# A change to a kernel

A Trainium2 kernel in raw Bass. Each change is traced through the code before it is run; then its result is given, and at the end why.

## The inputs

The reference program's inputs, by name, type and shape:

~~~text
L0_attn_hidden_states: float32 [4, 256, 512]
L0_attn_Wqkv: float32 [512, 544]
L0_attn_Wo: float32 [512, 512]
L0_ffn_qweight_gu: uint32 [64, 2752]
L0_ffn_qzeros_gu: uint32 [4, 344]
L0_ffn_scales_gu: float32 [4, 2752]
L0_ffn_g_idx_gu: int32 [512]
L0_ffn_qweight_down: uint32 [172, 512]
L0_ffn_qzeros_down: uint32 [10, 64]
L0_ffn_scales_down: float32 [10, 512]
L0_ffn_g_idx_down: int32 [1376]
~~~

## The kernel

This version passes the check below. Parts that the changes do not touch are left out, as marked.

~~~python
from contextlib import ExitStack
import numpy as np
import concourse.bass as bass
from concourse import mybir
F32 = mybir.dt.float32
F32R = mybir.dt.float32r
I32 = mybir.dt.int32
U8 = mybir.dt.uint8
BF16 = mybir.dt.bfloat16
ALU = mybir.AluOpType
ACT = mybir.ActivationFunctionType
AX_X = mybir.AxisListType.X
P = 128
EPS = 1e-5
STEP = 32
def alibi_slopes(n):
    cp2 = 2 ** int(np.floor(np.log2(n)))
    base = 2.0 ** (-2.0 ** (-(np.log2(cp2) - 3)))
    return [float(np.float32(v)) for v in base ** np.arange(1, n + 1, dtype=np.float64)]
class Steps:
    def __init__(self, eng, sem, base=0):
        self.eng, self.sem, self.base, self.n = eng, sem, base, 0
    def did(self, ins):
        ins.then_inc(self.sem, 1)
        self.n += 1
    def wait(self):
        self.eng.wait_ge(self.sem, self.base + self.n)
def macaron_block(nc, x_in, w_qkv, w_o, qw_gu, qz_gu, sc_gu, gi_gu, qw_d, qz_d, sc_d, gi_d, out):
    B, S, D = x_in.shape
    T = B * S
    HD = (w_qkv.shape[1] - D) // 2
    NH = D // HD
    F = qw_d.shape[0] * 8
    G_GU, G_D = sc_gu.shape[0], sc_d.shape[0]
    TT = T // P
    KT = D // P
    NJ = (F + P - 1) // P
    HALF = 4 * P
    NHALF = T // HALF
    SEC = (0, 3, 7, NJ)
    SECW = (SEC[1] * P, (SEC[2] - SEC[1]) * P, F - SEC[2] * P)
    NO = NH // 8
    NU = 3 * NO
    NS = NH // 2
    ROWS1 = list(range(SEC[1], NJ)) + list(range(SEC[1]))
    SLOPES = alibi_slopes(NH)
    WPR = F // 8
    assert (D, HD, S, TT % 4, NHALF) == (512, 16, 2 * P, 0, 2)
    def jw(j):
        return min(P, F - j * P)
    x_tiles = x_in.rearrange("b (t p) d -> (b t) p d", p=P)
    out_tiles = out.rearrange("b (t p) d -> (b t) p d", p=P)
    spill = [None] + [nc.dram_tensor(f"gate_up_part{n}", (P, 2 * KT * 2 * SECW[n]), F32, kind="Internal").ap()
                      for n in (1, 2)]
    s_rows = [nc.dram_tensor(f"scale_rows{n}", (G_GU, 2 * w), F32, kind="Internal").ap()
              for n, w in enumerate(SECW)]
    z_rows = [nc.dram_tensor(f"zero_rows{n}", (G_GU, 2 * w // 4), F32, kind="Internal").ap()
              for n, w in enumerate(SECW)]
    q_rows = nc.dram_tensor("q_rows", (B, 2, P, KT * S), F32, kind="Internal").ap()
    slope_rows = nc.dram_tensor("slope_rows", (2, HD, NS * S), F32, kind="Internal").ap()
    d_rows = nc.dram_tensor("down_rows", (G_D, D + D // 4), F32, kind="Internal").ap()
    at = [(nc.sbuf_base + 255) // 256 * 256]
    def place(name, shape, dt, size):
        t = nc.alloc_sbuf_tensor_at(name, shape, dt, offset=at[0])
        n = int(np.prod(shape[1:])) * size
        at[0] += (n + 63) // 64 * 64
        return t
# ... lines 68 to 96 left out
    zs = [place(f"zs{n}", [P, KT, 2, w], U8, 1) for n, w in enumerate(SECW)]
# ... lines 98 to 127 left out
    two = place("two", [P, 2, S], F32R, 4)
    far_at = tail_at + 2 * KT * 2 * SECW[1] * 4
    assert at[0] <= far_at
    at[0] = far_at
# ... lines 132 to 143 left out
    with ctx:
        bank = [ctx.enter_context(nc.psum_tensor(f"bank{n}", [P, 512], F32)) for n in range(6)]
        wide = ctx.enter_context(nc.psum_tensor("bank6_7", [P, 1024], F32))
        bank += [wide[:, 0:512], wide[:, 512:1024]]
        acc = bank[0:4]
        gate_ps, up_ps = bank[4], bank[5]
        def sem(name):
            return ctx.enter_context(nc.semaphore(name))
        x_in_s = [sem(f"x_loaded{n}") for n in range(5)]
        z_in = sem("gate_up_zeros_loaded")
        zd_in = sem("down_zeros_loaded")
        gi_in = sem("gate_up_groups_loaded")
        gi_d_in = sem("down_groups_loaded")
# ... lines 157 to 160 left out
        aw_in = sem("attn_weights_loaded")
        consts = sem("consts_ready")
        pool_step = sem("pool_step")
        dve_step = sem("dve_step")
        z_unpacked = [sem(f"zeros_unpacked{n}") for n in range(3)]
        z_bytes = [sem(f"zeros_as_bytes{n}") for n in range(3)]
        s_ok = [sem(f"scale_rows_in_dram{n}") for n in range(3)]
        z_ok = [sem(f"zero_rows_in_dram{n}") for n in range(3)]
        d_rows_ok = sem("down_rows_in_dram")
        gathered = [sem(f"rows_gathered{n}") for n in range(3)]
        d_gathered = [sem(f"down_rows_gathered{j}") for j in range(NJ)]
        low4_ok = sem("nibble_mask_ready")
        gu_w = sem("gate_up_weight")
        gu_hi = sem("gate_up_hi_ready")
        gu_lo = sem("gate_up_lo_ready")
        d_w = sem("down_weight")
        d_hi = sem("down_hi_ready")
        d_lo = sem("down_lo_ready")
        spilled = sem("tail_spilled")
        refilled = [sem(f"tile{j}_refilled") for j in range(SEC[1], NJ)]
        xn_ok = sem("xn_ready")
        tr_ok = sem("xn_transposed")
        xt_hi = sem("xt_hi_ready")
        xt_lo = sem("xt_lo_ready")
        gate_ok = sem("gate_done")
# ... lines 186 to 234 left out
        def tile_no(kind, s, t):
            return {"ffn": 4 * s + t + (8 if s >= 2 else 0), "attn": 8 + 2 * s + t}[kind]
        def jt(s, p):
            return ROWS1[p] if s == 1 else p
        def score_units(b, n):
            first = 2 + n if b == 1 else 4 * n // 3
            count = 1 + (n == 8) if b == 1 else 1 + (n % 3 == 2)
            return [] if b >= B or n > 8 else range(first, first + count)
        def ln_bank(b, t):
            return bank[6 + t] if b == 0 else (bank[7 - t] if b == 1 else bank[t])
        def kv_bank(b):
            return bank[6 + b] if b < 2 else bank[0]
        def q_bank(b, h):
            return bank[6 + h] if b == 0 else (bank[7 - h] if b == 1 else bank[1 - h])
        def out_bank(b, t):
            return bank[6 + t] if b == B - 1 else (bank[1 - t] if b == 0 else bank[t])
        def normed(b):
            return xa if b == B - 1 else at_t[:, b % 2, :, :]
        def section(j):
            n = 0 if j < SEC[1] else (1 if j < SEC[2] else 2)
            return n, slice((j - SEC[n]) * P, (j - SEC[n]) * P + jw(j))
        def w_gu(part, kt, gu, j):
            n, cols = section(j)
            return w_sec[n][:, part, kt, gu, cols]
        def gu_weights(part, j):
            n, cols = section(j)
            return w_sec[n][:, part, :, :, cols]
        def gu_product(j):
            return wide[:, 0:8 * jw(j)].rearrange("p (k g n) -> p k g n", k=KT, g=2)
        def d_weights(part, j):
            return w_d[0:jw(j), j, part, :]
        def tr_bank(s, t):
            return bank[t] if s == 0 else bank[6 + t % 2]
        @block.sync
        def _(sp):
            def load_raw(j):
                if j >= 3:
                    sp.wait_ge(gu_w, j - 2)
                for e in range(2):
                    src = bass.AP(qw_gu.tensor, j * P, [[2 * F, D // 8], [F, 2], [1, jw(j)]])
                    dst = raw[64 * e:64 * e + 64, j % 3, 0:2 * jw(j)].rearrange("p (g n) -> p g n", g=2)
                    sp.dma_start(dst, src).then_inc(raw_in[j % 3], 16)
            def load_raw_d(j):
                if j >= 2:
                    sp.wait_ge(d_w, j - 1)
                src = bass.AP(qw_d.tensor, j * (P // 8) * D, [[D, jw(j) // 8], [0, 8], [1, D]])
                sp.dma_start(raw_d[0:jw(j), j % 2, :], src).then_inc(raw_d_in[j % 2], 16)
            for t in range(4):
                sp.dma_start(x[:, t, :], x_tiles[t]).then_inc(x_in_s[t], 16)
            sp.wait_ge(z_bytes[0], 1)
            z_near = z8[0:2 * G_GU, 0:SECW[0]].bitcast(F32)
            sp.dma_start(z_rows[0].rearrange("r (g n) -> (r g) n", g=2), z_near).then_inc(z_ok[0], 16)
            load_raw(0)
# ... lines 288 to 291 left out
            for n in (1, 2):
                cols = z8[0:2 * G_GU, SEC[n] * P:SEC[n] * P + SECW[n]].bitcast(F32)
                sp.dma_start(z_rows[n].rearrange("r (g n) -> (r g) n", g=2), cols).then_inc(z_ok[n], 16)
            sp.wait_ge(z_bytes[2], 1)
            sp.dma_start(d_rows[:, D:D + D // 4], z8[32:32 + G_D, 0:D].bitcast(F32)).then_inc(d_rows_ok, 16)
            load_raw_d(1)
            for j in range(3, NJ + 1):
                if j < NJ:
                    load_raw(j)
                load_raw_d(j - 1)
                if j == 4:
                    for t in range(4, TT):
                        sp.dma_start(x[:, t, :], x_tiles[t]).then_inc(x_in_s[4], 16)
            sp.wait_ge(d_lo, NJ)
            sp.wait_ge(gu_lo, NJ)
            qkv_rows = w_qkv.rearrange("(k p) n -> p k n", p=P)
            sp.dma_start(wqkv[:, :, 0:D], qkv_rows[:, :, 0:D]).then_inc(aw_in, 16)
            sp.dma_start(wqkv[:, :, D + 8 * HD:D + 9 * HD], qkv_rows[:, :, D + HD:D + 2 * HD])\
                .then_inc(aw_in, 16)
            for c in (0, 2, 3, 4, 6, 7):
                cols = slice(D + c * HD, D + (c + 1) * HD)
                sp.dma_start(wqkv[:, :, cols], qkv_rows[:, :, D:D + HD]).then_inc(aw_in, 16)
            wo_rows = w_o.rearrange("(m o r) n -> m r o n", m=4, o=NO)
            for m in range(4):
                sp.dma_start(wo[32 * m:32 * m + 32, :, :], wo_rows[m]).then_inc(aw_in, 16)
            for n in (1, 2):
                part = w_sec[n][:, :, :, :, :].bitcast(F32).rearrange("p a k g n -> p (a k g n)")
# ... lines 319 to 330 left out
            def constant_rows(b):
                dst = qp[b][:, :, :].bitcast(F32).rearrange("p h q -> p (h q)")
                for s in range(2):
                    sp.dma_start(dst[64 * s + 16:64 * s + 32, :], slope_rows[s]).then_inc(q_in[b], 16)
            def q_to_dram(b, h):
                sp.wait_ge(a_qhi, 2 * b + h + 1)
                sp.wait_ge(a_qlo, 2 * b + h + 1)
                for part in range(2):
                    sp.dma_start(q_rows[b, part, :, 2 * h * S:2 * (h + 1) * S],
                                 qst[:, part, 2 * h:2 * h + 2, :].bitcast(F32).rearrange("p m q -> p (m q)"))\
                        .then_inc(q_out[b], 16)
            def q_to_rows(b, h):
                sp.wait_ge(q_out[b], 64 if b == 1 else 32 * (h + 1))
                dst = qp[b][:, :, :].bitcast(F32).rearrange("p (o m) q -> p o (m q)", o=NO)
                for s in range(2):
                    for row0, part in ((0, 0), (32, 1), (48, 0)):
                        src = bass.AP(q_rows.tensor, ((2 * b + part) * P + HD * s) * KT * S + 2 * h * S,
                                      [[KT * S, HD], [2 * HD * KT * S, NO], [1, 2 * S]])
                        rows = dst[64 * s + row0:64 * s + row0 + HD, :, 2 * h * S:2 * (h + 1) * S]
                        sp.dma_start(rows, src).then_inc(q_in[b], 16)
# ... lines 351 to 385 left out
        def _(pool):
# ... lines 387 to 397 left out
            nc.gpsimd.affine_select(out=swap[:, :], in_=swap[:, :], compare_op=ALU.is_ge, fill=-1e30,
                                    base=0, pattern=[[-1, P]], channel_multiplier=1).then_inc(causal_f, 1)
            def groups(cols, count):
                g, neg = gidx[:, cols], gneg[:, cols]
                st.did(nc.gpsimd.tensor_scalar(neg, g, 0.0, float(count), ALU.is_lt, ALU.mult))
                st.wait()
                st.did(nc.gpsimd.tensor_tensor(g, neg, g, ALU.add))
                st.wait()
                st.did(nc.gpsimd.tensor_scalar(g, g, float(count - 1), 0.0, ALU.min, ALU.max))
            def group_of(col):
                return bass.IndirectOffsetOnAxis(ap=gidx[:, col:col + 1], axis=0)
            def gather_scales(n, kt):
                s = w_sec[n][:, 0, kt, :, :].rearrange("p g n -> p (g n)").bitcast(F32)
                nc.gpsimd.indirect_dma_start(s, None, s_rows[n], group_of(kt)).then_inc(gathered[n], 16)
            def gather_zeros(n, kt):
                z = zs[n][:, kt, :, :].rearrange("p g n -> p (g n)").bitcast(F32)
                nc.gpsimd.indirect_dma_start(z, None, z_rows[n], group_of(kt)).then_inc(gathered[n], 16)
            def gather_down(j):
                row = bass.IndirectOffsetOnAxis(ap=gidx[0:jw(j), KT + j:KT + j + 1], axis=0)
                dst = w_d[0:jw(j), j, :, :].rearrange("p a n -> p (a n)")[:, 0:D + D // 4].bitcast(F32)
                nc.gpsimd.indirect_dma_start(dst, None, d_rows, row).then_inc(d_gathered[j], 16)
            pool.wait_ge(gi_sel, 2)
            groups(slice(0, KT), G_GU)
            st.wait()
            pool.wait_ge(s_ok[0], 16)
            for kt in range(KT):
                gather_scales(0, kt)
            pool.wait_ge(z_ok[0], 16)
            for kt in range(KT):
                gather_zeros(0, kt)
            pool.wait_ge(gi_d_in, 32)
            groups(slice(KT, KT + NJ), G_D)
            st.wait()
            pool.wait_ge(s_ok[1], 16)
            for kt in range(KT):
                gather_scales(1, kt)
                if kt == 0:
                    pool.wait_ge(z_ok[1], 16)
                gather_zeros(1, kt)
                if kt == 1:
                    pool.wait_ge(d_rows_ok, 32)
                    gather_down(0)
            gather_down(1)
            gather_down(2)
            pool.wait_ge(s_ok[2], 16)
            pool.wait_ge(z_ok[2], 16)
            for kt in range(KT):
                gather_scales(2, kt)
                gather_zeros(2, kt)
            gather_down(3)
            for j in range(4, NJ):
                gather_down(j)
            pool.wait_ge(d_lo, NJ)
            pool.wait_ge(gu_lo, NJ)
            for c in (1, 5):
                nc.gpsimd.memset(wqkv[:, :, D + c * HD:D + (c + 1) * HD], 0.0).then_inc(w_zeros, 1)
            pool.wait_ge(spilled, 32)
            pool.wait_ge(up_ok, NJ + 4)
            pool.wait_ge(slopes_ok, 4)
            nc.gpsimd.tensor_copy(qp_a[:, :, :],
                                  slope_in[:, :].unsqueeze(2).to_broadcast([P, NS, S])).then_inc(slopes_wide, 1)
            steps = kp[:, 2, :]
            st.did(nc.gpsimd.memset(kconst[:, :], 1.0))
            st.wait()
            st.did(nc.gpsimd.affine_select(out=kconst[:, :], in_=kconst[:, :], compare_op=ALU.is_ge, fill=0.0,
                                           base=3 * STEP, pattern=[[1, S]], channel_multiplier=-STEP))
            st.wait()
            nc.gpsimd.affine_select(out=steps, in_=kconst[:, :], compare_op=ALU.is_ge, fill=0.0, base=-2 * STEP - 1,
                                    pattern=[[-1, S]], channel_multiplier=STEP).then_inc(steps_ok, 1)
            pool.wait_ge(steps_ok, 1)
            st.did(nc.gpsimd.iota(kconst[:, :], [[1, S]], base=-P, channel_multiplier=0,
                                  allow_small_or_imprecise_dtypes=True))
            pool.wait_ge(masks_ok, 3)
            st.wait()
            far = vp[:, :, :, :, :].rearrange("p b t u d -> p (b t u d)")[:, 0:S]
            st.did(nc.gpsimd.tensor_scalar(far, kconst[:, :], kmask[:, 0:1], kmask[:, 1:2], ALU.is_ge, ALU.mult))
            st.did(nc.gpsimd.tensor_scalar(kconst[:, :], kconst[:, :], pmask[:, 2:3], pmask[:, 3:4], ALU.mult,
                                           ALU.add))
            st.wait()
            nc.gpsimd.tensor_tensor(kconst[:, :], kconst[:, :], far, ALU.add).then_inc(k_base, 1)
            pool.wait_ge(k_base, 1)
            nc.gpsimd.memset(vp[:, :, :, :, :], 1.0).then_inc(v_ones, 1)
            for b in range(B):
                for n in range(NU):
                    o, u = divmod(n, 3)
                    pool.wait_ge(a_exp, 2 * (NU * b + n) + 2)
                    if u < 2:
                        p = pt[o % 2][:, 2 * u:2 * u + 2, :, 0:P].rearrange("p h s q -> p (h s) q")
# ... lines 486 to 491 left out
        def _(act):
            gu3 = sc_gu.rearrange("r (g n) -> r g n", g=2)
            def scale_rows(n, cols, src):
                act.dma_start(s_rows[n].rearrange("r (g n) -> r g n", g=2)[:, :, cols], gu3[:, :, src])\
                    .then_inc(s_ok[n], 16)
            act.dma_start(zw[0:2 * G_GU, :], qz_gu.rearrange("r (g w) -> (r g) w", g=2)).then_inc(z_in, 16)
            for e in range(2):
                act.dma_start(graw[64 * e:64 * e + 64, :], gi_gu.rearrange("(r k) -> r k", k=2 * KT))\
                    .then_inc(gi_in, 16)
            scale_rows(0, slice(0, SECW[0]), slice(0, SECW[0]))
            act.dma_start(zw[32:32 + G_D, 0:D // 8], qz_d).then_inc(zd_in, 16)
            whole = F // P
            act.dma_start(gidx[:, KT:KT + whole], gi_d[0:whole * P].rearrange("(j p) -> p j", p=P),
                          allow_slow_non_contiguous=True)\
                .then_inc(gi_d_in, 16)
            act.wait_ge(gi_zeroed, 1)
            act.dma_start(gidx[0:F - whole * P, KT + whole:KT + NJ],
                          gi_d[whole * P:F].rearrange("(j p) -> p j", j=1),
                          allow_slow_non_contiguous=True).then_inc(gi_d_in, 16)
            scale_rows(1, slice(0, SECW[1]), slice(SEC[1] * P, SEC[2] * P))
            scale_rows(2, slice(0, SECW[2]), slice(SEC[2] * P, F))
            act.dma_start(d_rows[:, 0:D], sc_d).then_inc(d_rows_ok, 16)
            def xt_high(s, t):
                act.wait_ge(tr_ok, tile_no("ffn", s, t) + 1)
                src = tr_bank(s, t)[:, :].rearrange("p (k n) -> p k n", k=KT)
                nc.scalar.copy(xt[:, 0, :, t * P:(t + 1) * P], src).then_inc(xt_hi, 1)
            def gu_high(j):
                act.wait_ge(gu_w, j + 1)
                nc.scalar.copy(gu_weights(0, j), gu_product(j)).then_inc(gu_hi, 1)
            def d_high(j):
                act.wait_ge(d_w, j + 1)
                nc.scalar.copy(d_weights(0, j), wf[0:jw(j), j % 2, :]).then_inc(d_hi, 1)
            def silu(s, p):
                n = NJ * s + p
                act.wait_ge(gate_ok, n + 1)
                if n >= 2:
                    act.wait_ge(h_ok, n - 1)
                if n == 0:
                    for done in z_ok:
                        act.wait_ge(done, 16)
                    act.wait_ge(d_rows_ok, 32)
                nc.scalar.activation(sil[0:jw(jt(s, p)), n % 2, :], gate_ps[0:jw(jt(s, p)), :], ACT.Silu)\
                    .then_inc(sil_ok, 1)
            def h_high(s, p):
                n = NJ * s + p
                act.wait_ge(h_ok, n + 1)
                if n >= 2:
                    act.wait_ge(down_ok, n - 1)
                nc.scalar.copy(hs[0:jw(jt(s, p)), n % 2, 0, :], hf[0:jw(jt(s, p)), n % 2, :]).then_inc(h_hi, 1)
            def x_copy(b, t):
                act.wait_ge(tr_ok, tile_no("attn", b, t) + 1)
                nc.scalar.copy(xa[:, :, t * P:(t + 1) * P],
                               ln_bank(b, t)[:, :].rearrange("p (k n) -> p k n", k=KT)).then_inc(a_xt, 1)
            def k_high(b):
                act.wait_ge(a_kv, b + 1)
                if b >= 2:
                    act.wait_ge(m_in[b - 2], 64)
                else:
                    act.wait_ge(a_kp, b)
                nc.scalar.copy(two[:, 0, :], kv_bank(b)[:, 0:S]).then_inc(a_khi, 1)
            def q_high(b, h):
                act.wait_ge(a_q, 2 * b + h + 1)
                if b >= 1 and h == 0:
                    act.wait_ge(q_out[b - 1], 64)
                src = q_bank(b, h)[:, :].rearrange("p (m q) -> p m q", m=2)
                nc.scalar.activation(qst[:, 0, 2 * h:2 * h + 2, :], src, ACT.Copy, scale=HD ** -0.5)\
                    .then_inc(a_qhi, 1)
            def max_high(b):
                act.wait_ge(a_mt, b + 1)
                act.wait_ge(a_kp, min(b + 2, B))
                nc.scalar.copy(two[0:NH, 0, :], bank[6][0:NH, 0:S]).then_inc(a_mhi, 1)
            def max_to_rows(b):
                act.wait_ge(a_mhi, b + 1)
                act.wait_ge(a_mlo, b + 1)
                act.wait_ge(q_in[b], 16 * 14)
                for s in range(2):
                    for r in range(2):
                        act.dma_start(qp[b][64 * s + 18 + r:64 * s + 19 + r, :, :].bitcast(F32),
                                      two[s:NH:2, r, :].bitcast(F32)).then_inc(m_in[b], 16)
            def exps(b, n):
                o, u = divmod(n, 3)
                g, e = NO * b + o, NU * b + n
                if u < 2 and g >= 2:
                    act.wait_ge(a_near, g - 1)
                if u == 2 and g >= 1:
                    act.wait_ge(a_pv, g)
                for s in range(2):
                    act.wait_ge(a_st, 2 * e + s + 1)
                    dst = pt[o % 2][:, 2 * u:2 * u + 2, s, :] if u < 2 else pt_far[:, :, s, :]
                    src = bank[4 + s][:, :].rearrange("p (h q) -> p h q", h=2 if u < 2 else 4)
                    nc.scalar.activation(dst, src, ACT.Exp).then_inc(a_exp, 1)
            def even_heads(g):
                act.wait_ge(a_pv, g + 1)
                if g >= 1:
                    act.wait_ge(a_norm, g)
                    act.wait_ge(a_sw, g)
                for dst, m in ((num, 4), (den, 5)):
                    nc.scalar.activation(dst[:, :], bank[2][:, 0:S], ACT.Copy, scale=pmask[:, m:m + 1])\
                        .then_inc(a_even, 1)
            for t in range(4):
                xt_high(0, t)
            act.wait_ge(z_unpacked[1], 8)
            nc.scalar.copy(z8[0:2 * G_GU, SECW[0]:F], zi[0:2 * G_GU, SECW[0]:F]).then_inc(z_bytes[1], 1)
            act.wait_ge(z_unpacked[2], 8)
            nc.scalar.copy(z8[32:32 + G_D, 0:D], zi[32:32 + G_D, 0:D]).then_inc(z_bytes[2], 1)
            gu_high(0)
            gu_high(1)
            for j in range(NJ):
                silu(0, j)
                if j + 2 < NJ:
                    gu_high(j + 2)
                if j + 1 == NJ:
                    d_high(j)
                    xt_high(1, 0)
                    xt_high(1, 1)
                h_high(0, j)
                if j + 1 < NJ:
                    d_high(j)
            for t in range(2, 4):
                xt_high(1, t)
            for j in range(NJ):
                silu(1, j)
# ... lines 614 to 636 left out
            def between(b, n):
# ... lines 638 to 644 left out
                if (b, n) in ((0, 8), (1, 2)):
                    k_high(b + 2)
                if n == 9 and b + 1 < B:
                    max_high(b + 1)
                if n == 10 and b + 1 < B:
                    max_to_rows(b + 1)
                if b == B - 1 and n in (8, 10):
# ... lines 652 to 675 left out
        def _(dve):
            st = Steps(dve, dve_step)
            def moments(tiles):
                for t in tiles:
                    st.did(nc.vector.bn_stats(stats[:, t % 4, :], x[:, t, :]))
                st.wait()
                for t in tiles:
                    st.did(nc.vector.bn_aggr(mv[:, t, :], stats[:, t % 4, :]))
            def rstd_seed(half):
                a, u, y = nwt[:, 0, :], nwt[:, 1, :], rstd[:, 4 * half:4 * half + 4]
                st.wait()
                st.did(nc.vector.tensor_scalar(a, mv[:, 4 * half:4 * half + 4, 1], EPS, None, ALU.add))
                st.wait()
                st.did(nc.vector.tensor_scalar(u.bitcast(I32), a.bitcast(I32), 1, None,
                                               ALU.logical_shift_right))
                st.wait()
                st.did(nc.vector.tensor_scalar(y.bitcast(I32), u.bitcast(I32), -1.0, float(0x5f3759df),
                                               ALU.mult, ALU.add))
                st.did(nc.vector.tensor_scalar(a, a, -0.5, None, ALU.mult))
            def rstd_step(half):
                a, u, y = nwt[:, 0, :], nwt[:, 1, :], rstd[:, 4 * half:4 * half + 4]
                st.wait()
                st.did(nc.vector.tensor_tensor(u, y, y, ALU.mult))
                st.wait()
                st.did(nc.vector.tensor_tensor(u, u, a, ALU.mult))
                st.wait()
                st.did(nc.vector.scalar_tensor_tensor(out=y, in0=u, scalar=1.5, in1=y, op0=ALU.add,
                                                      op1=ALU.mult))
            def rstds(half):
                rstd_seed(half)
                for _ in range(3):
                    rstd_step(half)
                st.wait()
            def xn_tile(n, tile, spread=False):
                if n >= 2:
                    dve.wait_ge(tr_ok, n - 1)
                dst, src = xn[:, n % 2, :], x[:, tile, :]
                if spread:
                    dst = dst.rearrange("p (k e r) -> p k e r", k=KT, e=2)
                    src = src.rearrange("p (r k e) -> p k e r", k=KT, e=2)
                nc.vector.tensor_scalar(dst, src, mv[:, tile, 0:1],
                                        rstd[:, tile:tile + 1], ALU.subtract, ALU.mult).then_inc(xn_ok, 1)
            def xt_low(s, t):
                dve.wait_ge(xt_hi, 4 * s + t + 1)
                src = tr_bank(s, t)[:, :].rearrange("p (k n) -> p k n", k=KT)
                nc.vector.tensor_tensor(xt[:, 1, :, t * P:(t + 1) * P], src,
                                        xt[:, 0, :, t * P:(t + 1) * P].bitcast(F32), ALU.subtract)\
                    .then_inc(xt_lo, 1)
            def ffn_xn(s, t):
                xn_tile(tile_no("ffn", s, t), 4 * (s % 2) + t, spread=True)
            def gu_weight(j):
                n, cols = section(j)
                dve.wait_ge(raw_in[j % 3], 32 * (j // 3 + 1))
                words = raw[:, j % 3, 0:2 * jw(j)]
                st.did(nc.vector.tensor_scalar(words, words, shifts[:, 0:1], low4[:, :].bitcast(I32),
                                               ALU.logical_shift_right, ALU.bitwise_and))
                dve.wait_ge(gathered[n], 128)
                if j >= 1:
                    dve.wait_ge(gu_lo, j)
                st.wait()
                q = words.bitcast(U8).rearrange("p (g n k) -> p k g n", g=2, k=KT)
                w = gu_product(j)
                st.did(nc.vector.scalar_tensor_tensor(out=w, in0=q, scalar=1.0, in1=zs[n][:, :, :, cols],
                                                      op0=ALU.subtract, op1=ALU.subtract))
                st.wait()
                nc.vector.tensor_tensor(w, w, gu_weights(0, j).bitcast(F32), ALU.mult).then_inc(gu_w, 1)
            def gu_low(j):
                dve.wait_ge(gu_hi, j + 1)
                nc.vector.tensor_tensor(gu_weights(1, j), gu_product(j), gu_weights(0, j).bitcast(F32),
                                        ALU.subtract).then_inc(gu_lo, 1)
            def d_weight(j):
                dve.wait_ge(raw_d_in[j % 2], 16 * (j // 2 + 1))
                words, w = raw_d[0:jw(j), j % 2, :], wf[0:jw(j), j % 2, :]
                st.did(nc.vector.tensor_scalar(words, words, shifts[0:jw(j), 1:2], 15,
                                               ALU.logical_shift_right, ALU.bitwise_and))
                dve.wait_ge(d_gathered[j], 16)
                if j >= 2:
                    dve.wait_ge(d_lo, j - 1)
                st.wait()
                st.did(nc.vector.scalar_tensor_tensor(out=w, in0=words, scalar=1.0,
                                                      in1=d_weights(1, j).bitcast(U8)[:, 0:D],
                                                      op0=ALU.subtract, op1=ALU.subtract))
                st.wait()
                nc.vector.tensor_tensor(w, w, d_weights(0, j).bitcast(F32), ALU.mult).then_inc(d_w, 1)
            def d_low(j):
                dve.wait_ge(d_hi, j + 1)
                nc.vector.tensor_tensor(d_weights(1, j), wf[0:jw(j), j % 2, :], d_weights(0, j).bitcast(F32),
                                        ALU.subtract).then_inc(d_lo, 1)
            def h_mul(s, p):
                n = NJ * s + p
                dve.wait_ge(up_ok, n + 1)
                dve.wait_ge(sil_ok, n + 1)
                if n >= 2:
                    dve.wait_ge(h_hi, n - 1)
                nc.vector.tensor_tensor(hf[0:jw(jt(s, p)), n % 2, :], sil[0:jw(jt(s, p)), n % 2, :],
                                        up_ps[0:jw(jt(s, p)), :], ALU.mult).then_inc(h_ok, 1)
            def h_low(s, p):
                n = NJ * s + p
                dve.wait_ge(h_hi, n + 1)
                nc.vector.tensor_tensor(hs[0:jw(jt(s, p)), n % 2, 1, :], hf[0:jw(jt(s, p)), n % 2, :],
                                        hs[0:jw(jt(s, p)), n % 2, 0, :].bitcast(F32), ALU.subtract)\
                    .then_inc(h_lo, 1)
            def ffn_out(s, tiles=range(4)):
                for t in tiles:
                    dve.wait_ge(*((sum_ok, 3 * s + t + 1) if t < 3 else (down_ok, NJ * (s + 1))))
                    r = x[:, 4 * (s % 2) + t, :]
                    nc.vector.scalar_tensor_tensor(out=r, in0=acc[t][:, :], scalar=0.5, in1=r,
                                                   op0=ALU.mult, op1=ALU.add).then_inc(x_upd, 1)
            dve.wait_ge(pool_step, 1)
            st.did(nc.vector.tensor_scalar(shifts[:, 0:1], pid[:, 0:1], 64, 4, ALU.bitwise_and,
                                           ALU.logical_shift_right))
            st.did(nc.vector.tensor_scalar(shifts[:, 1:2], pid[:, 0:1], 7, 2, ALU.bitwise_and,
                                           ALU.logical_shift_left))
            dve.wait_ge(low4_ok, 1)
            def unpack(n, rows, lo, hi):
                z = zi[rows, 8 * lo:8 * hi].rearrange("p (w e) -> p w e", e=8)
                for e in range(8):
                    nc.vector.tensor_scalar(z[:, :, e], zw[rows, lo:hi], 4 * e, 15,
                                            ALU.logical_shift_right, ALU.bitwise_and)\
                        .then_inc(z_unpacked[n], 1)
            dve.wait_ge(z_in, 16)
            unpack(0, slice(0, 2 * G_GU), 0, SECW[0] // 8)
            dve.wait_ge(z_unpacked[0], 8)
            nc.vector.tensor_copy(z8[0:2 * G_GU, 0:SECW[0]], zi[0:2 * G_GU, 0:SECW[0]]).then_inc(z_bytes[0], 1)
            dve.wait_ge(gi_in, 32)
            for e in range(2):
                rows = slice(64 * e, 64 * e + 64)
                nc.vector.tensor_copy(gidx[rows, 0:KT], graw[rows, e:2 * KT:2]).then_inc(gi_sel, 1)
            for t in range(4):
                dve.wait_ge(x_in_s[t], 16)
                st.did(nc.vector.bn_stats(stats[:, t, :], x[:, t, :]))
            st.wait()
            for t in range(4):
                st.did(nc.vector.bn_aggr(mv[:, t, :], stats[:, t, :]))
            rstds(0)
            ffn_xn(0, 0)
            ffn_xn(0, 1)
            for t in range(4):
                xt_low(0, t)
                if t < 2:
                    ffn_xn(0, t + 2)
            unpack(1, slice(0, 2 * G_GU), SECW[0] // 8, F // 8)
            dve.wait_ge(zd_in, 16)
            unpack(2, slice(32, 32 + G_D), 0, D // 8)
            for j in range(2):
                gu_weight(j)
                gu_low(j)
            for j in range(NJ):
                if j + 1 < NJ:
                    if j + 2 < NJ:
                        gu_weight(j + 2)
                    h_mul(0, j)
                    d_weight(j)
                    if j + 2 < NJ:
                        gu_low(j + 2)
                    h_low(0, j)
                    d_low(j)
                else:
                    d_weight(j)
# ... lines 835 to 878 left out
            def key_steps():
                row, thr, far = pid[:, 1:2], kmask[:, 0:1], kmask[:, 1:2]
                st.did(nc.vector.tensor_scalar(row, pid[:, 0:1], 63, 0, ALU.bitwise_and, ALU.logical_shift_right))
                st.wait()
                st.did(nc.vector.tensor_copy(thr, row))
                st.wait()
                st.did(nc.vector.tensor_scalar(far, thr, 20.0, -1e30, ALU.is_ge, ALU.mult))
                st.did(nc.vector.tensor_scalar(pmask[:, 7:8], thr, 28.0, None, ALU.is_lt))
                st.wait()
                nc.vector.tensor_tensor(far, far, pmask[:, 7:8], ALU.mult).then_inc(masks_ok, 1)
                nc.vector.tensor_scalar(thr, thr, -19.0 - P / STEP, float(STEP), ALU.add, ALU.mult)\
                    .then_inc(masks_ok, 1)
# ... lines 891 to 908 left out
            def tables():
                dve.wait_ge(consts, 1)
                dve.wait_ge(causal_f, 1)
                st.did(nc.vector.tensor_copy(ident_b[:, :], ident[:, :]))
                st.did(nc.vector.tensor_copy(causal[:, :], swap[:, :]))
                st.wait()
                to, of = (t[:, :].rearrange("p (i u d) -> p i u d", u=2, d=HD) for t in (swap, ident))
                for u in range(2):
                    nc.vector.tensor_copy(to[:, :, u, :], of[:, :, 1 - u, :]).then_inc(tables_ok, 1)
            def maxima(b, k):
                o, u = divmod(k, 3)
                e = NU * b + k
                if k == 0 and b >= 1:
                    dve.wait_ge(a_mt, b)
                h0, heads = (4 * o, 4) if u == 0 else (4 * o + 2 * u - 2, 2)
                for s in range(2):
                    dve.wait_ge(a_s, 2 * e + s + 1)
                    nc.vector.tensor_reduce(nm[:, min(u, 1), 2 * h0 + s:2 * (h0 + heads) + s - 1:2],
                                            bank[6 + s][:, :].rearrange("p (h n) -> p h n", h=heads),
                                            AX_X, ALU.max, negate=True).then_inc(a_max, 1)
            def max_low(b):
                dve.wait_ge(a_mhi, b + 1)
                nc.vector.tensor_tensor(two[0:NH, 1, :], bank[6][0:NH, 0:S], two[0:NH, 0, :].bitcast(F32),
                                        ALU.subtract).then_inc(a_mlo, 1)
            def q_low(b, h):
                dve.wait_ge(a_qhi, 2 * b + h + 1)
                src = q_bank(b, h)[:, :].rearrange("p (m q) -> p m q", m=2)
                nc.vector.scalar_tensor_tensor(out=qst[:, 1, 2 * h:2 * h + 2, :], in0=src, scalar=HD ** -0.5,
                                               in1=qst[:, 0, 2 * h:2 * h + 2, :].bitcast(F32),
                                               op0=ALU.mult, op1=ALU.subtract).then_inc(a_qlo, 1)
            def k_low(b):
                if b == 0:
# ... lines 941 to 960 left out
            def odd_heads(g):
                dve.wait_ge(a_even, 2 * g + 2)
                for dst, m in ((num, 5), (den, 4)):
                    nc.vector.scalar_tensor_tensor(out=dst[:, :], in0=bank[2][:, S:2 * S],
                                                   scalar=pmask[:, m:m + 1], in1=dst[:, :],
                                                   op0=ALU.mult, op1=ALU.add).then_inc(a_odd, 1)
            def normalise(g):
                b, o = divmod(g, NO)
                dve.wait_ge(a_sw, g + 1)
                if b >= 2:
                    dve.wait_ge(a_y, 2 * (b - 1))
                ps = bank[3][:, (g % 2) * S:(g % 2) * S + S]
                st.did(nc.vector.reciprocal(den[:, :], ps))
                st.wait()
                nc.vector.tensor_tensor(normed(b)[:, o, :], num[:, :], den[:, :], ALU.mult).then_inc(a_norm, 1)
            def attn_out(b, t):
                dve.wait_ge(a_y, 2 * b + t + 1)
                r = x[:, 2 * b + t, :]
                nc.vector.tensor_tensor(r, r, out_bank(b, t)[:, :], ALU.add).then_inc(a_x, 1)
            for j in range(NJ):
                def units(slot):
                    k = 3 * (j - 6) + slot - 2
                    if 0 <= k < NU:
                        maxima(0, k)
# ... lines 985 to 1018 left out
            def between(b, n):
# ... lines 1020 to 1044 left out
                if b == B - 1:
# ... lines 1046 to 1056 left out
                    if n in (8, 10):
                        for t in range(2):
                            xt_low(2, n - 8 + t)
                        if n == 8:
                            ffn_xn(2, 2)
                            ffn_xn(2, 3)
                if n == 9 and b + 1 < B:
                    max_low(b + 1)
            for b in range(B):
                for n in range(NU):
# ... lines 1067 to 1069 left out
                    g = NO * b + n // 3
                    if n % 3 == 2 and g >= 1:
                        odd_heads(g - 1)
                    if n % 3 == 0 and g >= 2:
                        normalise(g - 2)
                    for k in units[1:2]:
# ... lines 1076 to 1103 left out
                h_low(3, j)
            ffn_out(3)
        @block.tensor
        def _(pe):
            def transposes(n, ps):
                pe.wait_ge(xn_ok, n + 1)
                for k in range(KT):
                    ins = nc.tensor.transpose(ps[:, k * P:(k + 1) * P], xn[:, n % 2, k * P:(k + 1) * P],
                                              ident[:, :])
                ins.then_inc(tr_ok, 1)
            def ffn_transposes(s, t):
                if s == 1 and t == 0:
                    pe.wait_ge(gu_lo, NJ)
                if s >= 1 and t >= 2:
                    pe.wait_ge(xt_lo, 4 * s + t - 1)
                transposes(tile_no("ffn", s, t), tr_bank(s, t))
            PARTS = ((0, 0), (1, 0), (0, 1))
            def gate_up(s, p, gu):
                n, j = NJ * s + p, jt(s, p)
                if p == 0 and gu == 0:
                    pe.wait_ge(xt_hi, 4 * (s + 1))
                    pe.wait_ge(xt_lo, 4 * (s + 1))
                if s == 2 and j >= SEC[1] and gu == 0:
                    pe.wait_ge(refilled[j - SEC[1]], 16)
                if s == 2 and p == 0 and gu == 0:
                    pe.wait_ge(a_exp, 2 * NU * B)
                if n >= 1:
                    pe.wait_ge(*((sil_ok, n) if gu == 0 else (h_ok, n)))
                ps = (gate_ps, up_ps)[gu]
                for k in range(KT):
                    if s == 0 and gu == 0 and k == 0:
                        pe.wait_ge(gu_hi, j + 1)
                        pe.wait_ge(gu_lo, j + 1)
                    for q, (a, b) in enumerate(PARTS):
                        ins = nc.tensor.matmul(ps[0:jw(j), :], w_gu(a, k, gu, j), xt[:, b, k, :],
                                               start=(k == 0 and q == 0), stop=(k == KT - 1 and q == 2))
                ins.then_inc((gate_ok, up_ok)[gu], 1)
            def down(s, p):
                n, j = NJ * s + p, jt(s, p)
                pe.wait_ge(h_hi, n + 1)
                pe.wait_ge(h_lo, n + 1)
                if s == 0:
                    pe.wait_ge(d_hi, j + 1)
                    pe.wait_ge(d_lo, j + 1)
                if s in (1, 3) and p == 0:
                    pe.wait_ge(x_upd, 4 * s)
                if s == 2 and p == 0:
                    pe.wait_ge(a_norm, NO * B)
                    pe.wait_ge(xt_lo, 12)
                for t in range(4):
                    for q, (a, b) in enumerate(PARTS):
                        ins = nc.tensor.matmul(acc[t][:, :], hs[0:jw(j), n % 2, a, t * P:(t + 1) * P],
                                               w_d[0:jw(j), j, b, :],
                                               start=(p == 0 and q == 0), stop=(p == NJ - 1 and q == 2))
                    if p == NJ - 1 and t < 3:
                        ins.then_inc(sum_ok, 1)
                ins.then_inc(down_ok, 1)
# ... lines 1161 to 1174 left out
            def project_q(b, h, steps=range(8)):
                if steps[0] == 0:
                    pe.wait_ge(a_xt, 2 * b + 2)
                    if h == 1 and b == 1:
                        pe.wait_ge(a_kp, b)
                        pe.wait_ge(a_vp, 2 * b)
# ... lines 1181 to 1218 left out
            def max_transposes(b):
                pe.wait_ge(a_max, 2 * NU * (b + 1))
                for t in range(2):
                    ins = nc.tensor.transpose(bank[6][0:NH, t * P:(t + 1) * P], nm[:, t, :], ident[:, :])
                ins.then_inc(a_mt, 1)
# ... lines 1224 to 1254 left out
            def far_values(g):
                b, o = divmod(g, NO)
                pe.wait_ge(a_sel, 3 * g + 3)
                for u in range(2):
                    for i in range(4):
                        ins = nc.tensor.matmul(bank[2][32 * i:32 * i + 32, u * S + P:(u + 1) * S],
                                               vp[:, b % 3, 1, u, :], pt_far[:, i, u, :],
                                               start=False, stop=True, skip_group_check=True)
                ins.then_inc(a_pv, 1)
            def swap_sums(g):
                pe.wait_ge(a_odd, 2 * g + 2)
                if g >= 2:
                    pe.wait_ge(a_norm, g - 1)
                nc.tensor.matmul(bank[3][:, (g % 2) * S:(g % 2) * S + S], swap[:, :], den[:, :], start=True,
                                 stop=True).then_inc(a_sw, 1)
            def project_out(b, t, steps):
                pe.wait_ge(a_norm, NO * b + steps[-1] + 1)
                for k in steps:
                    ins = nc.tensor.matmul(out_bank(b, t)[:, :], normed(b)[:, k, t * P:(t + 1) * P],
                                           wo[:, k, :], start=(k == 0), stop=(k == KT - 1))
                if steps[-1] == KT - 1:
                    ins.then_inc(a_y, 1)
# ... lines 1277 to 1327 left out
                def unit(slot):
                    k = 3 * (j - 6) + slot - 2
                    if 0 <= k < NU:
                        scores(0, k)
# ... lines 1332 to 1412 left out
_INS = ["L0_attn_hidden_states", "L0_attn_Wqkv", "L0_attn_Wo", "L0_ffn_qweight_gu", "L0_ffn_qzeros_gu",
        "L0_ffn_scales_gu", "L0_ffn_g_idx_gu", "L0_ffn_qweight_down", "L0_ffn_qzeros_down",
        "L0_ffn_scales_down", "L0_ffn_g_idx_down"]
def kernel(**inputs):
# ... lines 1417 to 1420 left out
    for name in _INS:
# ... lines 1422 to 1425 left out
        args.append(nc.dram_tensor(f"in_{name}", a.shape, mybir.dt.from_np(a.dtype), kind="ExternalInput").ap())
    shape = inputs["L0_attn_hidden_states"].shape
    out = nc.dram_tensor("out", shape, F32, kind="ExternalOutput").ap()
# ... lines 1429 to 1432 left out
~~~

## The check

Each version is built for the chip and then run in the instruction-level simulator with its race detector on. The run must end, and the outputs must be finite and agree with the reference within bounds. A version can fail by a data race, a semaphore race, a deadlock, NaN or inf, wrong values, a read of memory that it has not written, or a refusal by the build. The simulator fills memory that was never written with NaN and refuses most reads of bytes that still belong to an earlier tile.

## Change 1, to the kernel above

~~~diff
--- before.py
+++ after.py
@@ -170,6 +170,9 @@
         gathered = [sem(f"rows_gathered{n}") for n in range(3)]
         d_gathered = [sem(f"down_rows_gathered{j}") for j in range(NJ)]
         low4_ok = sem("nibble_mask_ready")
+        first_w = sem("first_gate_up_weight")
+        first_hi = sem("first_gate_up_hi_ready")
+        first_lo = sem("first_gate_up_lo_ready")
         gu_w = sem("gate_up_weight")
         gu_hi = sem("gate_up_hi_ready")
         gu_lo = sem("gate_up_lo_ready")
@@ -261,6 +264,8 @@
             return w_sec[n][:, part, :, :, cols]
         def gu_product(j):
             return wide[:, 0:8 * jw(j)].rearrange("p (k g n) -> p k g n", k=KT, g=2)
+        def first_product(g):
+            return bank[6 + g][:, :].rearrange("p (k n) -> p k n", k=KT)
         def d_weights(part, j):
             return w_d[0:jw(j), j, part, :]
         def tr_bank(s, t):
@@ -268,8 +273,10 @@
         @block.sync
         def _(sp):
             def load_raw(j):
-                if j >= 3:
-                    sp.wait_ge(gu_w, j - 2)
+                if j >= 4:
+                    sp.wait_ge(gu_w, j - 3)
+                elif j == 3:
+                    sp.wait_ge(first_w, 2)
                 for e in range(2):
                     src = bass.AP(qw_gu.tensor, j * P, [[2 * F, D // 8], [F, 2], [1, jw(j)]])
                     dst = raw[64 * e:64 * e + 64, j % 3, 0:2 * jw(j)].rearrange("p (g n) -> p g n", g=2)
@@ -303,7 +310,7 @@
                     for t in range(4, TT):
                         sp.dma_start(x[:, t, :], x_tiles[t]).then_inc(x_in_s[4], 16)
             sp.wait_ge(d_lo, NJ)
-            sp.wait_ge(gu_lo, NJ)
+            sp.wait_ge(gu_lo, NJ - 1)
             qkv_rows = w_qkv.rearrange("(k p) n -> p k n", p=P)
             sp.dma_start(wqkv[:, :, 0:D], qkv_rows[:, :, 0:D]).then_inc(aw_in, 16)
             sp.dma_start(wqkv[:, :, D + 8 * HD:D + 9 * HD], qkv_rows[:, :, D + HD:D + 2 * HD])\
@@ -448,7 +455,7 @@
             for j in range(4, NJ):
                 gather_down(j)
             pool.wait_ge(d_lo, NJ)
-            pool.wait_ge(gu_lo, NJ)
+            pool.wait_ge(gu_lo, NJ - 1)
             for c in (1, 5):
                 nc.gpsimd.memset(wqkv[:, :, D + c * HD:D + (c + 1) * HD], 0.0).then_inc(w_zeros, 1)
             pool.wait_ge(spilled, 32)
@@ -516,7 +523,7 @@
                 src = tr_bank(s, t)[:, :].rearrange("p (k n) -> p k n", k=KT)
                 nc.scalar.copy(xt[:, 0, :, t * P:(t + 1) * P], src).then_inc(xt_hi, 1)
             def gu_high(j):
-                act.wait_ge(gu_w, j + 1)
+                act.wait_ge(gu_w, j)
                 nc.scalar.copy(gu_weights(0, j), gu_product(j)).then_inc(gu_hi, 1)
             def d_high(j):
                 act.wait_ge(d_w, j + 1)
@@ -588,13 +595,15 @@
                 for dst, m in ((num, 4), (den, 5)):
                     nc.scalar.activation(dst[:, :], bank[2][:, 0:S], ACT.Copy, scale=pmask[:, m:m + 1])\
                         .then_inc(a_even, 1)
-            for t in range(4):
-                xt_high(0, t)
             act.wait_ge(z_unpacked[1], 8)
             nc.scalar.copy(z8[0:2 * G_GU, SECW[0]:F], zi[0:2 * G_GU, SECW[0]:F]).then_inc(z_bytes[1], 1)
             act.wait_ge(z_unpacked[2], 8)
             nc.scalar.copy(z8[32:32 + G_D, 0:D], zi[32:32 + G_D, 0:D]).then_inc(z_bytes[2], 1)
-            gu_high(0)
+            for t in range(4):
+                xt_high(0, t)
+            for g in range(2):
+                act.wait_ge(first_w, g + 1)
+                nc.scalar.copy(gu_weights(0, 0)[:, :, g, :], first_product(g)).then_inc(first_hi, 1)
             gu_high(1)
             for j in range(NJ):
                 silu(0, j)
@@ -723,24 +732,48 @@
                     .then_inc(xt_lo, 1)
             def ffn_xn(s, t):
                 xn_tile(tile_no("ffn", s, t), 4 * (s % 2) + t, spread=True)
-            def gu_weight(j):
-                n, cols = section(j)
+            def gu_words(j):
                 dve.wait_ge(raw_in[j % 3], 32 * (j // 3 + 1))
                 words = raw[:, j % 3, 0:2 * jw(j)]
                 st.did(nc.vector.tensor_scalar(words, words, shifts[:, 0:1], low4[:, :].bitcast(I32),
                                                ALU.logical_shift_right, ALU.bitwise_and))
+                return words.bitcast(U8).rearrange("p (g n k) -> p k g n", g=2, k=KT)
+            def first_weights():
+                q, cols = gu_words(0), slice(0, P)
+                dve.wait_ge(gathered[0], 128)
+                st.wait()
+                def less_zeros(g):
+                    st.did(nc.vector.scalar_tensor_tensor(out=first_product(g), in0=q[:, :, g, :], scalar=1.0,
+                                                          in1=zs[0][:, :, g, cols],
+                                                          op0=ALU.subtract, op1=ALU.subtract))
+                def scaled(g):
+                    st.wait()
+                    nc.vector.tensor_tensor(first_product(g), first_product(g), gu_weights(0, 0)[:, :, g, :].bitcast(F32),
+                                            ALU.mult).then_inc(first_w, 1)
+                def low(g):
+                    dve.wait_ge(first_hi, g + 1)
+                    nc.vector.tensor_tensor(gu_weights(1, 0)[:, :, g, :], first_product(g),
+                                            gu_weights(0, 0)[:, :, g, :].bitcast(F32), ALU.subtract)\
+                        .then_inc(first_lo, 1)
+                less_zeros(0)
+                scaled(0)
+                less_zeros(1)
+                low(0)
+                scaled(1)
+                low(1)
+            def gu_weight(j):
+                n, cols = section(j)
+                q = gu_words(j)
                 dve.wait_ge(gathered[n], 128)
-                if j >= 1:
-                    dve.wait_ge(gu_lo, j)
-                st.wait()
-                q = words.bitcast(U8).rearrange("p (g n k) -> p k g n", g=2, k=KT)
+                dve.wait_ge(*((gu_lo, j - 1) if j >= 2 else (first_lo, 2)))
+                st.wait()
                 w = gu_product(j)
                 st.did(nc.vector.scalar_tensor_tensor(out=w, in0=q, scalar=1.0, in1=zs[n][:, :, :, cols],
                                                       op0=ALU.subtract, op1=ALU.subtract))
                 st.wait()
                 nc.vector.tensor_tensor(w, w, gu_weights(0, j).bitcast(F32), ALU.mult).then_inc(gu_w, 1)
             def gu_low(j):
-                dve.wait_ge(gu_hi, j + 1)
+                dve.wait_ge(gu_hi, j)
                 nc.vector.tensor_tensor(gu_weights(1, j), gu_product(j), gu_weights(0, j).bitcast(F32),
                                         ALU.subtract).then_inc(gu_lo, 1)
             def d_weight(j):
@@ -797,10 +830,13 @@
             unpack(0, slice(0, 2 * G_GU), 0, SECW[0] // 8)
             dve.wait_ge(z_unpacked[0], 8)
             nc.vector.tensor_copy(z8[0:2 * G_GU, 0:SECW[0]], zi[0:2 * G_GU, 0:SECW[0]]).then_inc(z_bytes[0], 1)
+            unpack(1, slice(0, 2 * G_GU), SECW[0] // 8, F // 8)
             dve.wait_ge(gi_in, 32)
             for e in range(2):
                 rows = slice(64 * e, 64 * e + 64)
                 nc.vector.tensor_copy(gidx[rows, 0:KT], graw[rows, e:2 * KT:2]).then_inc(gi_sel, 1)
+            dve.wait_ge(zd_in, 16)
+            unpack(2, slice(32, 32 + G_D), 0, D // 8)
             for t in range(4):
                 dve.wait_ge(x_in_s[t], 16)
                 st.did(nc.vector.bn_stats(stats[:, t, :], x[:, t, :]))
@@ -814,12 +850,9 @@
                 xt_low(0, t)
                 if t < 2:
                     ffn_xn(0, t + 2)
-            unpack(1, slice(0, 2 * G_GU), SECW[0] // 8, F // 8)
-            dve.wait_ge(zd_in, 16)
-            unpack(2, slice(32, 32 + G_D), 0, D // 8)
-            for j in range(2):
-                gu_weight(j)
-                gu_low(j)
+            first_weights()
+            gu_weight(1)
+            gu_low(1)
             for j in range(NJ):
                 if j + 1 < NJ:
                     if j + 2 < NJ:
@@ -1113,7 +1146,7 @@
                 ins.then_inc(tr_ok, 1)
             def ffn_transposes(s, t):
                 if s == 1 and t == 0:
-                    pe.wait_ge(gu_lo, NJ)
+                    pe.wait_ge(gu_lo, NJ - 1)
                 if s >= 1 and t >= 2:
                     pe.wait_ge(xt_lo, 4 * s + t - 1)
                 transposes(tile_no("ffn", s, t), tr_bank(s, t))
@@ -1131,9 +1164,12 @@
                     pe.wait_ge(*((sil_ok, n) if gu == 0 else (h_ok, n)))
                 ps = (gate_ps, up_ps)[gu]
                 for k in range(KT):
-                    if s == 0 and gu == 0 and k == 0:
-                        pe.wait_ge(gu_hi, j + 1)
-                        pe.wait_ge(gu_lo, j + 1)
+                    if s == 0 and j == 0 and k == 0:
+                        pe.wait_ge(first_hi, gu + 1)
+                        pe.wait_ge(first_lo, gu + 1)
+                    if s == 0 and j >= 1 and gu == 0 and k == 0:
+                        pe.wait_ge(gu_hi, j)
+                        pe.wait_ge(gu_lo, j)
                     for q, (a, b) in enumerate(PARTS):
                         ins = nc.tensor.matmul(ps[0:jw(j), :], w_gu(a, k, gu, j), xt[:, b, k, :],
                                                start=(k == 0 and q == 0), stop=(k == KT - 1 and q == 2))
~~~

### Trace

1. The hunks in order.
   - Three new semaphores: `first_w`, `first_hi`, `first_lo`.
   - New view `first_product(g)` on `bank[6 + g]`, as [128, 4, 128].
   - `load_raw`: the gate for slot `j % 3` becomes `first_w` 2 (j = 3) or `gu_w` j-3 (j >= 4).
   - SP and Pool: `gu_lo` NJ becomes NJ-1 before the `wqkv` writes.
   - `gu_high`: `gu_w` j+1 becomes j.
   - ACT prologue: the two `z8` copies move ahead of `xt_high`; `gu_high(0)` becomes two half copies.
   - DVE: `gu_weight` is split into `gu_words` and the rest; `first_weights` is added; counts drop by one.
   - DVE prologue: `unpack(1)` and `unpack(2)` move up before the moments.
   - PE: `gu_lo` NJ-1 in `ffn_transposes`; in `gate_up`, tile 0 waits on `first_*` in both halves.

2. Shapes of `first_product`. `bank[6]` is `wide[:, 0:512]` and `bank[7]` is `wide[:, 512:1024]`, each 512 fp32 = 2048 bytes, exactly one bank. KT = 4 and n = 128 fill it. `q` is "p k g n", so `q[:, :, g, :]` is [128, 4, 128], and `zs[0][:, :, g, cols]` with `cols = slice(0, P)` is the same; SECW[0] = 384 contains it. `gu_weights(0, 0)[:, :, g, :]` is also [128, 4, 128]. The layouts agree. The output is fp32 in PSUM and starts on a bank boundary. In `scaled`, in0 is PSUM and in1 SBUF, so only one tensor input lies in PSUM, which the Trainium skill's "PSUM — Partial Sum Buffer" requires of a VectorE instruction. The operands in SBUF all start at partition 0.

3. DVE self-ordering in `first_weights`. `gu_words(0)` waits `raw_in[0]` 32 (two DMAs of 16), then `st.did` on the in-place shift; `st.wait()` precedes `less_zeros(0)`. `less_zeros(0)` is counted, and `scaled(0)` begins with `st.wait()`. `less_zeros(1)` is counted and touches bank 7 only. `low(0)` reads bank 6 written by `scaled(0)`, which carries `first_w` rather than `st`. Is it ordered? `low(0)` waits `first_hi` 1, whose ACT copy ran after `act.wait_ge(first_w, 1)`, so completion of `scaled(0)` is implied. `scaled(1)` waits the step count that includes `less_zeros(1)`. `low(1)` waits `first_hi` 2, hence `first_w` 2.

4. Can two engines meet in one bank? While ACT copies bank 6 (after `first_w` 1), DVE runs `less_zeros(1)` on bank 7. DVE comes back to bank 6 only in `low(0)` after `first_hi` 1. Then `scaled(1)` writes bank 7, ACT reads bank 7 after `first_w` 2, and DVE's next step is `low(1)` behind `first_hi` 2. On PE, `tr_bank(0, t)` is `bank[t]`, banks 0 to 3, and gate/up use banks 4 and 5. Banks 6 and 7 alternate cleanly.

5. In-place scales. ACT's copy for g = 0 overwrites the scales at `gu_weights(0, 0)[:, :, 0, :]`; `scaled(0)` has read those before `first_w` 1. Meanwhile `scaled(1)` reads `[:, :, 1, :]`, other bytes in the g dimension. ACT's second copy waits `first_w` 2. `low(g)` writes part 1 of the same g. The scales arrive under `gathered[0]` 128: 4 scale and 4 zero DMAs of 16 = 128, the full count.

6. First trips of the numbered chain, j = 1. `gu_weight(1)` waits `first_lo` 2; `low(1)` is the second and last increment, and DVE's `low(0)` precedes it on the same semaphore, so 2 needs both. Both banks have then been read by ACT and DVE, and `gu_product(1)` may overwrite `wide`. `gu_w` goes to 1, `gu_high(1)` waits `gu_w` 1, `gu_hi` goes to 1, `gu_low(1)` waits `gu_hi` 1, `gu_lo` goes to 1. For j = 2: `gu_weight(2)` waits `gu_lo` 1, `gu_high(2)` waits `gu_w` 2. Last trip j = NJ-1: `gu_w` NJ-1, `gu_lo` NJ-1. Nothing increments them for tile 0, so the final counts are NJ-1, matching the three changed waits on SP, Pool and PE.

7. Does NJ-1 still imply that tile 0 is done? `gu_lo` 1 came after `gu_weight(1)` waited `first_lo` 2, so yes. An unseen wait on `gu_lo` NJ would hang; lines 319 to 330 of SP follow a wait that already covers tail readiness. No printed line keeps the old count.

8. Raw slots. `load_raw(3)` refills slot 0 behind `first_w` 2. Slot 0's last readers are `less_zeros(0)` and `less_zeros(1)`, both waited for through `st` before `scaled(1)`. `load_raw(4)` refills slot 1 behind `gu_w` 1, tile 1's product. For j = 6: `gu_w` 3, tile 3, slot 0. Right throughout. The waits `raw_in[j % 3]` at 32, 64 are unaltered, and a second load for a slot is issued only after the first was consumed, so no count can be met by mixed loads.

9. PE. With p = 0, `gate_up(0, 0, 0)` waits `first_hi` 1 and `first_lo` 1: part 0 and part 1 of g = 0 are complete. `gate_up(0, 0, 1)` waits 2 and 2 before any use of g = 1. The condition `j == 0` is reached for s = 0 only. For j >= 1 the wait sits on gu = 0 with counts j, and both g halves are in one `gu_high(j)`/`gu_low(j)`. Nothing unready is read.

10. Prologue move on DVE. `unpack(1)` needs `zw[0:2 * G_GU]`, covered by `z_in` 16 already waited. `unpack(2)` needs rows 32 onward, behind `zd_in` 16, moved with it. The ACT DMA for `zd_in` is issued before ACT's `gi_zeroed` wait and before any compute wait, so no cycle forms there. ACT's copies wait `z_unpacked[1]` 8 and `z_unpacked[2]` 8, each fed by eight instructions. They write `z8[:, SECW[0]:F]` and rows 32 onward; `z_near`, which SP may still be reading, is columns 0 to SECW[0] of the low rows. Disjoint.

11. Deadlock after the ACT reorder. ACT now waits for the unpacks before `xt_high(0, 0)`. DVE issues both unpacks before `ffn_xn(0, 0)`, and neither waits on ACT compute. `ffn_xn(0, 2)` waits `tr_ok` 1, fed by PE; `xt_low` waits `xt_hi`, fed by ACT after the copies. `first_weights` waits `gathered[0]`, fed by Pool after `z_ok[0]`, behind `z_bytes[0]` from DVE earlier. SP's `load_raw(3)` on `first_w` 2 needs, of the raw slots, only slot 0, loaded before. All chains run forward.

12. Aliasing is the open point: does `zi` or `zw` share bytes with `xn`, now written while ACT may still be copying `zi`? The placement lines 98 to 127 are left out. The printed wait on `z_ok` in `silu` shows that something near `sil` shares the zeros' area, and ACT's own copies still precede `silu`, with `z_ok` and `d_rows_ok` still awaited. For `xn` no printed line shows an overlap, so nothing is guessed.

13. Weighing. The riskiest new access is ACT's half copy over the scales while DVE scales the other half; `act.wait_ge(first_w, g + 1)` and the separate banks close it. The counts shifted by one all agree. Residual risk is unseen aliasing of `zi` and an unseen old count. The forecast is that the version passes.

Verdict before the run: it passes the check (chance of passing: 88 in 100).

### Result

The version passed the check. It also gave the right result on a Trainium2 chip.

## Why change 1 passed

A near version failed with a data race:

~~~text
PsumBankConflict: PSUM bank conflict (core 0): Activation READ(bank6_7) and the earlier DVE WRITE(bank6_7) both use PSUM bank 6, partitions 0-31, and nothing orders them: the earlier instruction is DVE instruction #62 and engine Activation is only synchronized with DVE instructions through #61.
[cut]
~~~

From that version to this one:

~~~diff
--- before.py
+++ after.py
@@ -265,4 +265,6 @@
         def gu_product(j):
             return wide[:, 0:8 * jw(j)].rearrange("p (k g n) -> p k g n", k=KT, g=2)
+        def first_product(g):
+            return bank[6 + g][:, :].rearrange("p (k n) -> p k n", k=KT)
         def d_weights(part, j):
             return w_d[0:jw(j), j, part, :]
@@ -602,5 +604,5 @@
             for g in range(2):
                 act.wait_ge(first_w, g + 1)
-                nc.scalar.copy(gu_weights(0, 0)[:, :, g, :], gu_product(0)[:, :, g, :]).then_inc(first_hi, 1)
+                nc.scalar.copy(gu_weights(0, 0)[:, :, g, :], first_product(g)).then_inc(first_hi, 1)
             gu_high(1)
             for j in range(NJ):
@@ -738,18 +740,18 @@
                 return words.bitcast(U8).rearrange("p (g n k) -> p k g n", g=2, k=KT)
             def first_weights():
-                q, w, cols = gu_words(0), gu_product(0), slice(0, P)
+                q, cols = gu_words(0), slice(0, P)
                 dve.wait_ge(gathered[0], 128)
                 st.wait()
                 def less_zeros(g):
-                    st.did(nc.vector.scalar_tensor_tensor(out=w[:, :, g, :], in0=q[:, :, g, :], scalar=1.0,
+                    st.did(nc.vector.scalar_tensor_tensor(out=first_product(g), in0=q[:, :, g, :], scalar=1.0,
                                                           in1=zs[0][:, :, g, cols],
                                                           op0=ALU.subtract, op1=ALU.subtract))
                 def scaled(g):
                     st.wait()
-                    nc.vector.tensor_tensor(w[:, :, g, :], w[:, :, g, :], gu_weights(0, 0)[:, :, g, :].bitcast(F32),
+                    nc.vector.tensor_tensor(first_product(g), first_product(g), gu_weights(0, 0)[:, :, g, :].bitcast(F32),
                                             ALU.mult).then_inc(first_w, 1)
                 def low(g):
                     dve.wait_ge(first_hi, g + 1)
-                    nc.vector.tensor_tensor(gu_weights(1, 0)[:, :, g, :], w[:, :, g, :],
+                    nc.vector.tensor_tensor(gu_weights(1, 0)[:, :, g, :], first_product(g),
                                             gu_weights(0, 0)[:, :, g, :].bitcast(F32), ALU.subtract)\
                         .then_inc(first_lo, 1)
~~~

The change lets ACT copy the gate half of tile 0 while DVE starts the up half, and PSUM is where that could most easily have broken. `scaled(0)` raises `first_w` to 1, and DVE then issues `less_zeros(1)` before it waits for ACT. Nothing orders that write against ACT's first copy, so the two must use different banks.

`return bank[6 + g][:, :].rearrange("p (k n) -> p k n", k=KT)` provides this: half 0 fills bank 6 and half 1 fills bank 7, 4 x 128 = 512 columns each.

The near version used `gu_product(0)[:, :, g, :]`, laid out "p (k g n)". There half 0 occupies columns 0-127, 256-383, 512-639 and 768-895, so both halves lie in both banks. Its message reports an Activation read against an earlier DVE write in bank 6, with ACT synchronized only through #61. The pair is likely ACT's first copy and `less_zeros(1)` as #62.

The deciding rule is in the message and in the Trainium skill's "PSUM — Partial Sum Buffer": two engines on one bank and quadrant collide even at disjoint columns. Later returns to the banks are ordered: `low(g)` waits `first_hi`, and `gu_weight(1)` waits `first_lo` 2.

The trace in hindsight. The forecast was right. Step 4 decided it: ACT reads bank 6 while `less_zeros(1)` writes bank 7, the separation that the near version lacked. Step 4's "DVE comes back to bank 6 only in `low(0)`" is false taken literally: `gu_weight(1)` also writes both banks, behind `first_lo` 2, as step 6 itself traces. Steps 5 and 13 are also wrong that ACT's half copy overwrites scales while DVE scales the other half: DVE runs `low(0)`, which waits `first_hi` 1, before `scaled(1)`, and ACT's second copy waits `first_w` 2, so a half copy can overlap only `less_zeros(1)`. No other false step was found; 4 x 16 + 4 x 16 = 128 and the final count NJ-1 recount correctly. Step 7 leaned on left-out SP lines, and step 12 guessed at an area shared near `sil`. For the tested run, the pass settles both doubts, an unseen old `gu_lo` count and aliasing of `zi`; the correct chip result agrees.

To carry over. When a change splits one PSUM product so that two engines work on different halves at once, map each half's columns to banks: disjoint columns are not enough if both halves touch the same bank and quadrant with no wait between them.
